# A change to a kernel

A Trainium2 kernel in raw Bass. Each change is traced through the code before it is run; then its result is given, and at the end why.

## The inputs

From the reference program:

~~~python
kernel_name = 'mk_vit_tower_d2_tok_img256_r4_dd1f3c'
~~~

The reference program's inputs, by name, type and shape:

~~~text
x: float32 [8, 3, 128, 128]
L0_tok_conv_w: float32 [64, 3, 16, 16]
L0_tok_conv_b: float32 [64]
L0_tok_ln_w: float32 [64]
L0_tok_ln_b: float32 [64]
L0_tok_qkv_w: float32 [192, 64]
L0_tok_qkv_b: float32 [192]
L0_tok_proj_w: float32 [64, 64]
L0_tok_proj_b: float32 [64]
L0_tok_ff_w1: float32 [256, 64]
L0_tok_ff_b1: float32 [256]
L0_tok_ff_w2: float32 [64, 256]
L0_tok_ff_b2: float32 [64]
L0_attn_Wq: float32 [64, 64]
L0_attn_bq: float32 [64]
L0_attn_Wk: float32 [64, 64]
L0_attn_bk: float32 [64]
L0_attn_Wv: float32 [64, 64]
L0_attn_bv: float32 [64]
L0_ffn_ln1_w: float32 [64]
L0_ffn_ln2_w: float32 [64]
L0_ffn_wq: float32 [64, 64]
L0_ffn_wk: float32 [32, 64]
L0_ffn_wv: float32 [32, 64]
L0_ffn_wo: float32 [64, 64]
L0_ffn_router_w: float32 [8, 64]
L0_ffn_w1: float32 [8, 170, 64]
L0_ffn_w2: float32 [8, 64, 170]
L0_ffn_w3: float32 [8, 170, 64]
L1_attn_Wqkv: float32 [192, 64]
L1_attn_ln1_g: float32 [64]
L1_attn_ln1_b: float32 [64]
L1_attn_W1: float32 [64, 64]
L1_attn_b1: float32 [64]
L1_attn_W2: float32 [64, 64]
L1_attn_b2: float32 [64]
L1_attn_ln2_g: float32 [64]
L1_attn_ln2_b: float32 [64]
L1_ffn_gate_w: float32 [64, 8]
L1_ffn_gate_b: float32 [8]
L1_ffn_w1: float32 [8, 64, 256]
L1_ffn_b1: float32 [8, 256]
L1_ffn_w2: float32 [8, 256, 64]
L1_ffn_b2: float32 [8, 64]
~~~

## The kernel

This version passes the check below. Parts that the changes do not touch are left out, as marked.

~~~python
from contextlib import ExitStack
import numpy as np
import concourse.bass as bass
from concourse import mybir
F32 = mybir.dt.float32
F32R = mybir.dt.float32r
BF16 = mybir.dt.bfloat16
U32 = mybir.dt.uint32
ALU = mybir.AluOpType
ACT = mybir.ActivationFunctionType
AX_X = mybir.AxisListType.X
P = 128
B, D, N = 8, 64, 64
T = B * N
NC = T // P
KC = 3 * 16 * 16 // P
HF = 256
NE = 8
HID = int(8 / 3 * D)
HC = -(-NE * HID // P)
HALF = T // 2
CAP = -(-5 * T // (4 * NE))
NEG = -1e30
COMB_DVE = (1, 2, 3, 4, 5, 7)
COMB_BANK = (1, 7, 0, 2)
NORMS = ["emb", "pre_attn", "pre_ffn", "rms", "pre_l1", "l1a", "l1b", "pre_moe"]
KEEP_CLOCK = {
    ("in_conv", 0): (24, 1),
}
RING = 5
LEAD = 3
LAG = 3
PAT_PARTS = [slice(0, 2), slice(2, 4), slice(4, KC)]
FLOAT_MAX = float(np.finfo(np.float32).max)
INF_TO = 1e4
def layout(parts):
    at, n = {}, 0
    for name, width in parts:
        at[name] = (n, n + width)
        n += width
    return at, n
ROWS, ROWS_N = layout([("ln_w", D), ("ln_b", D), ("pe", D), ("ff_b2", D), ("ln1_g", D), ("ln1_b", D),
                       ("ln2_g", D), ("ln2_b", D)])
COLS, COLS_N = layout([("conv_b", 1), ("ff_b2", 1), ("ln1_w", 1), ("ln2_w", 1), ("moe_b1", 2 * NE)])
# ... lines 45 to 48 left out
CON, CON_N = layout([("ident", P), ("mask8", 8), ("vmask8", D), ("mask4", 4), ("vmask4", D), ("cos", N),
                     ("sin", N), ("causal", N), ("pair", P), ("bm", 72), ("iota8", NE), ("slots", CAP),
                     ("slotid", 1), ("expert", NE), ("both", D)])
def vit_tower(nc: bass.Bass, pat, wconv, rows, cols, w65, w64, ff2, f13, fw2, m1, m2, mb2, con, sel, tri, out):
    with ExitStack() as ctx:
        def sb(name, shape, dt=F32):
            return ctx.enter_context(nc.sbuf_tensor(name, shape, dt))
        def sem(name):
            return ctx.enter_context(nc.semaphore(name))
        ps = ctx.enter_context(nc.psum_tensor("ps", [P, 8, 512], F32))
        rows_s = sb("rows_s", [P, ROWS_N])
        cols_s = sb("cols_s", [P, COLS_N])
        w65_s = sb("w65_s", [D + 1, W65_N])
        w64_s = sb("w64_s", [D, W64_N])
        ff2_s = sb("ff2_s", [P, 2, D])
        fw2s = sb("fw2s", [P, HC, 2, D], F32R)
        m2_s = sb("m2_s", [P, NE, 2, D])
        mb2_s = sb("mb2_s", [CAP, NE, D])
        con_s = sb("con_s", [P, CON_N])
        sel_s = sb("sel_s", [2 * NE, HC * P], F32R)
        tri_s = sb("tri_s", [P, 2, P], BF16)
        def row(name):
            return rows_s[:, ROWS[name][0]:ROWS[name][1]]
        def col(name, n=P):
            return cols_s[0:n, COLS[name][0]:COLS[name][1]]
        def w5(name):
            return w65_s[:, W65[name][0]:W65[name][1]]
        def w4(name):
            return w64_s[:, W64[name][0]:W64[name][1]]
        def con_(name, n=P):
            return con_s[0:n, CON[name][0]:CON[name][1]]
        ident = con_("ident")
        idle = sb("idle", [P, 512], BF16)
        spare = sb("spare", [1, 2])
# ... lines 83 to 88 left out
        def stats_tiles(name):
            return sb(name + "_st", [P, NC, 6]), sb(name + "_mv", [P, NC, 2]), sb(name + "_ve", [P, NC, 2]), \
                sb(name + "_rs", [P, NC, 2])
        ln = {k: stats_tiles(k) for k in NORMS}
        yn = sb("yn", [P, NC, D])
        h0 = sb("h0", [P, NC, D])
# ... lines 95 to 102 left out
        nmx = sb("nmx", [P, NC])
# ... lines 104 to 111 left out
        mx4 = sb("mx4", [P, NC, 4])
# ... lines 113 to 117 left out
        flT = sb("flT", [P, T])
# ... lines 119 to 144 left out
        prob = sb("prob", [P, NC])
# ... lines 146 to 148 left out
        with ExitStack() as first_stages:
            def early(name, shape, dt=F32):
                return first_stages.enter_context(nc.sbuf_tensor(name, shape, dt))
# ... lines 152 to 200 left out
        with ExitStack() as first_experts:
            def moe(name, shape, dt=F32):
                return first_experts.enter_context(nc.sbuf_tensor(name, shape, dt))
# ... lines 204 to 214 left out
        ysum = sb("ysum", [P, NC, D])
        y7 = sb("y7", [P, NC, D])
        finite = sb("finite", [P, NC, D], U32)
        above = sb("above", [P, NC, D])
        below = sb("below", [P, NC, D])
        ynum = sb("ynum", [P, NC, D])
        h6 = sb("h6", [P, NC, D])
        in_conv, in_pat, in_small, in_w, in_big = sem("in_conv"), [sem("in_pat%d" % n) for n in range(len(PAT_PARTS))], \
            sem("in_small"), sem("in_w"), sem("in_big")
        out_stored = sem("out_stored")
        dve_step, act_step, pool_step = sem("dve_step"), sem("act_step"), sem("pool_step")
        S = {}
        for name in """split_down k8_copy q8_copy pT8_act flT hid_dve combT_pool prob idle late_setup hgh hgl setup mconst conv_ps conv_f conv_t h0 h0_ps h0T ff1a_ps g0
            ff2a_ps fT qk8_ps v8_ps k8 k8x v8 s8_ps s8 p8 pT8_ps pT8 o8_ps o8 o8T_ps o8T proj_ps h1 h1T_ps
            h1T ff1b_ps g1 ff2b_ps h2 n2 n2T_ps n2T aqk_ps av_ps aqk av sa_ps sa pa paT_ps paT oa_ps h3 r3
            r3T_ps r3T q4_ps k4_ps v4_ps q4bd k4x v4 s4_ps s4 p4 pT4_ps pT4 o4_ps o4 o4T_ps o4T wo_ps x4 fl
            flT_ps fs rt_ps lse lexp gpart gT_ps gT split a_ps b_ps gc_ps asil sb hgb moe_ps moeT moeTb_ps h4
            x5 x5T_ps x5T lq_ps lkv_ps eq ek phq phk kv_ps kv t5_ps y5 x1 x1T_ps x1T l1h_ps g5 l1y_ps y6 x7
            x7T_ps x7T g_ps lse1 lex1 oh1b cum_ps disp bufT_ps bufT code cod_ps codb combT hid_ps hid y_ps
            ybs comb_ps h6 variance rstd""".split():
            S[name] = sem(name)
        block = ctx.enter_context(nc.Block())
        def norm_count(name, h):
            return 2 * NORMS.index(name) + h + 1
        def half(h):
            return slice(h * HALF, (h + 1) * HALF)
        def chunks(h):
            return slice(2 * h, 2 * h + 2)
        def tok(c):
            return slice(c * P, (c + 1) * P)
        def bank(h, i):
            return ps[:, 4 * h + i, :]
# ... lines 247 to 265 left out
                sp.wait_ge(S["h6"], h + 1)
                sp.dma_start(out.rearrange("(c p) d -> p c d", p=P)[:, chunks(h)], h6[:, chunks(h)]).then_inc(
                    out_stored, 16)
            sp.wait_ge(out_stored, 32)
        @block.gpsimd
        def _(pool):
            pool.memset(mhalf[:], -0.5).then_inc(S["mconst"], 1)
            pool.memset(q_bd[:], 0.0)
            pool.memset(q4_bd[:], 0.0).then_inc(S["setup"], 1)
            def rsqrt(name, n):
                for h in range(2):
                    pool.wait_ge(S["variance"], norm_count(name, h))
                    ve, rs = ln[name][2], ln[name][3]
                    pool.tensor_tensor(rs[:, chunks(h), 0:n], ve[:, chunks(h), 0:n],
                                       mhalf[:, 0:2 * n].rearrange("p (c n) -> p c n", n=n),
                                       ALU.pow).then_inc(S["rstd"], 1)
            pool.wait_ge(S["mconst"], 1)
            rsqrt("emb", 1)
            pool.wait_ge(in_big, 16 * 7)
            pool.tensor_copy(sel_s[:], sel_f[:])
            pool.tensor_copy(tri_s[:], tri_f[:]).then_inc(S["split"], 1)
            pool.wait_ge(S["split"], 2)
            for j in range(2):
                pool.tensor_tensor(f13l[:, j], f13_s[:, j], f13h[:, j], ALU.subtract)
            pool.wait_ge(S["split_down"], 1)
            pool.tensor_tensor(fw2s[:, :, 1], fw2_s[:], fw2s[:, :, 0], ALU.subtract)
            pool.tensor_tensor(m1l[:], m1_s[:], m1h[:], ALU.subtract).then_inc(S["split"], 1)
            rsqrt("pre_attn", 1)
            rsqrt("pre_ffn", 2)
            rsqrt("rms", 1)
            pool.memset(v1[:], 0.0).then_inc(S["late_setup"], 1)
            for n, tile in enumerate((x1T, g5, x7T)):
                pool.wait_ge(S["late_setup"], n + 1)
                pool.memset(tile[D:D + 1, :], 1.0).then_inc(S["late_setup"], 1)
            pool.wait_ge(S["late_setup"], 4)
            for i in range(HC):
                pool.wait_ge(S["hgh"], i + 1)
                if i >= RING:
                    pool.wait_ge(S["moe_ps"], i - RING + 1)
                pool.tensor_tensor(hgs[:, i % RING, 1], hgb[:, i % RING], hgs[:, i % RING, 0],
                                   ALU.subtract).then_inc(S["hgl"], 1)
            rsqrt("pre_l1", 1)
            rsqrt("l1a", 1)
            rsqrt("l1b", 1)
            rsqrt("pre_moe", 1)
            pool.wait_ge(S["codb"], 1)
            for e in range(NE):
                if e not in COMB_DVE:
                    pool.tensor_scalar(combT[:, e], codb[:], con_("slotid", CAP), float(128 * e), ALU.subtract,
                                       ALU.is_equal).then_inc(S["combT_pool"], 1)
        @block.vector
        def _(dve):
            steps = [0]
            def link(ins):
                steps[0] += 1
                ins.then_inc(dve_step, 1)
                dve.wait_ge(dve_step, steps[0])
            def stats(name, src, h, eps):
                st, mv_, ve, _ = ln[name]
                for c in range(2 * h, 2 * h + 2):
                    last = dve.bn_stats(st[:, c, :], src[:, c - 2 * h, :])
                link(last)
                for c in range(2 * h, 2 * h + 2):
                    last = dve.bn_aggr(mv_[:, c, :], st[:, c, :])
                link(last)
                dve.tensor_scalar(ve[:, chunks(h), 0:1], mv_[:, chunks(h), 1:2], eps, None,
                                  ALU.add).then_inc(S["variance"], 1)
            def mean(name, c):
                return ln[name][1][:, c, 0:1]
            def rstd(name, c, i=0):
                return ln[name][3][:, c, i:i + 1]
            dve.memset(spare[:], 0.0)
            dve.memset(idle[:], 0.0).then_inc(S["idle"], 1)
            for tile in (h0T, fT, o8T):
                dve.memset(tile[D:D + 1, :], 1.0)
            dve.memset(v8[:, :, :, 16:18], 0.0)
            link(dve.memset(v4[:, :, :, 32:34], 0.0))
            for i in range(2):
                dve.memset(v8[i * N:(i + 1) * N, :, :, 16 + i:17 + i], 1.0)
                last = dve.memset(v4[i * N:(i + 1) * N, :, :, 32 + i:33 + i], 1.0)
            last.then_inc(S["setup"], 1)
            dve.wait_ge(in_small, 32)
            link(dve.tensor_tensor(lnb_pe[:], row("ln_b"), row("pe"), ALU.add))
            for h in range(2):
                dve.wait_ge(S["conv_t"], h + 1)
                stats("emb", bank(h, 1)[:, 0:P].rearrange("p (c d) -> p c d", c=2), h, 1e-5)
            for h in range(2):
                dve.wait_ge(S["rstd"], norm_count("emb", h))
                for c in range(2 * h, 2 * h + 2):
                    src = bank(h, 1)[:, (c % 2) * D:(c % 2 + 1) * D]
                    last = dve.scalar_tensor_tensor(yn[:, c, :], src, mean("emb", c), row("ln_w"), ALU.subtract,
                                                    ALU.mult)
                link(last)
                for c in range(2 * h, 2 * h + 2):
                    last = dve.scalar_tensor_tensor(h0[:, c, :], yn[:, c, :], rstd("emb", c), lnb_pe[:], ALU.mult,
                                                    ALU.add)
                last.then_inc(S["h0"], 1)
            dve.wait_ge(S["setup"], 2)
            for h in range(2):
                dve.wait_ge(S["k8_copy"], h + 1)
                dve.tensor_tensor(k8x[:, chunks(h)],
                                  k8[:, chunks(h), :].unsqueeze(2).to_broadcast([P, 2, 8, N]),
# ... lines 368 to 385 left out
            for c in range(NC):
# ... lines 387 to 389 left out
                dve.tensor_tensor(o8[:, c, :].rearrange("p (g i d) -> p g i d", g=4, i=2),
                                  src[:, :, 0:16].rearrange("p g (i d) -> p g i d", i=2),
                                  ri8[:, c].unsqueeze(3).to_broadcast([P, 4, 2, 8]), ALU.mult).then_inc(S["o8"], 1)
            for h in range(2):
                dve.wait_ge(S["proj_ps"], h + 1)
                dve.tensor_tensor(h1[:, chunks(h)], bank(h, 1)[:, 0:P].rearrange("p (c d) -> p c d", c=2),
                                  h0[:, chunks(h)], ALU.add).then_inc(S["h1"], 1)
            for h in range(2):
                dve.wait_ge(S["h1"], h + 1)
# ... lines 399 to 405 left out
            for h in range(2):
                dve.wait_ge(S["rstd"], norm_count("pre_attn", h))
                for c in range(2 * h, 2 * h + 2):
                    last = dve.tensor_scalar(n2[:, c], h2[:, c], mean("pre_attn", c), rstd("pre_attn", c),
                                             ALU.subtract, ALU.mult)
                last.then_inc(S["n2"], 1)
            for h in range(2):
                dve.wait_ge(S["av_ps"], h + 1)
                dve.tensor_copy(av[:, chunks(h)], bank(h, 3)[:, 0:P].rearrange("p (c d) -> p c d", c=2)).then_inc(
                    S["av"], 1)
            for h in range(2):
                dve.wait_ge(S["sa_ps"], h + 1)
                for c in range(2 * h, 2 * h + 2):
                    last = dve.scalar_tensor_tensor(sa[:, c], bank(h, 0)[:, (c % 2) * P:(c % 2 + 1) * P],
                                                    float(D) ** -0.5, con_("pair"), ALU.mult, ALU.add)
                link(last)
                dve.tensor_reduce(nmx[:, chunks(h)], sa[:, chunks(h)], AX_X, ALU.max, negate=True).then_inc(S["sa"], 1)
            for h in range(2):
                dve.wait_ge(S["paT_ps"], h + 1)
                dve.tensor_copy(paT[:, chunks(h)], bank(h, 1)[:, 0:2 * P].rearrange("p (c d) -> p c d", c=2)).then_inc(
                    S["paT"], 1)
            for h in range(2):
                dve.wait_ge(S["pa"], 2 * h + 2)
                link(dve.reciprocal(ria[:, chunks(h)], suma[:, chunks(h)]))
                dve.wait_ge(S["oa_ps"], h + 1)
                for c in range(2 * h, 2 * h + 2):
                    last = dve.scalar_tensor_tensor(h3[:, c], bank(h, 2)[:, (c % 2) * D:(c % 2 + 1) * D],
                                                    ria[:, c:c + 1], h2[:, c], ALU.mult, ALU.add)
                last.then_inc(S["h3"], 1)
            for h in range(2):
# ... lines 436 to 440 left out
                for c in range(2 * h, 2 * h + 2):
                    last = dve.bn_aggr(mv_[:, c, :], st[:, c, :])
                link(last)
                dve.tensor_scalar(ve[:, chunks(h), 0:1], mv_[:, chunks(h), 1:2], 1e-5, None, ALU.add)
                dve.tensor_scalar(ve[:, chunks(h), 1:2], mv_[:, chunks(h), 1:2], 1.0 + 1e-6, 1e-11, ALU.mult,
                                  ALU.add).then_inc(S["variance"], 1)
            for h in range(2):
                dve.wait_ge(S["rstd"], norm_count("pre_ffn", h))
                for c in range(2 * h, 2 * h + 2):
                    last = dve.tensor_scalar(r3[:, c], h3[:, c], mean("pre_ffn", c), rstd("pre_ffn", c, 1),
                                             ALU.subtract, ALU.mult)
                last.then_inc(S["r3"], 1)
                for c in range(2 * h, 2 * h + 2):
                    last = dve.tensor_scalar(x3[:, c], h3[:, c], mean("pre_ffn", c), rstd("pre_ffn", c),
                                             ALU.subtract, ALU.mult)
                link(last)
            for h in range(2):
                for w, ready in ((0, "q4_ps"), (1, "k4_ps")):
                    dve.wait_ge(S[ready], h + 1)
                    src = bank(h, w).rearrange("p (r c i t) -> p r c i t", r=2, c=2, i=2)
                    for i in range(2):
                        rr = slice(i * D, (i + 1) * D)
                        dve.tensor_tensor(rope[rr, w, chunks(h), 0, :], src[rr, 0, :, i, :],
                                          con_s[rr, CON["cos"][0]:CON["cos"][1]].unsqueeze(1).to_broadcast([D, 2, N]),
                                          ALU.mult)
# ... lines 466 to 475 left out
                    else:
                        link(dve.tensor_tensor(k4[:, chunks(h)], rope[:, 1, chunks(h), 0, :],
                                               rope[:, 1, chunks(h), 1, :], ALU.add))
                        dve.tensor_tensor(k4x[:, chunks(h)],
                                          k4[:, chunks(h), :].unsqueeze(2).to_broadcast([P, 2, 4, N]),
                                          con_("mask4").unsqueeze(1).unsqueeze(3).to_broadcast([P, 2, 4, N]),
                                          ALU.mult).then_inc(S["k4x"], 1)
                dve.wait_ge(S["v4_ps"], h + 1)
                dve.tensor_tensor(v4[:, 4 * h:4 * h + 4, :, 0:32],
                                  bank(h, 2)[:, 0:4 * D].rearrange("p (b g d) -> p b g d", b=4, g=2),
                                  con_("vmask4").rearrange("p (g d) -> p g d", g=2).unsqueeze(1)
                                  .to_broadcast([P, 4, 2, 32]), ALU.mult).then_inc(S["v4"], 1)
            for c in range(NC):
                dve.wait_ge(S["s4_ps"], 2 * (c // 2) + 2)
                src = bank(c // 2, 3)[:, (c % 2) * 256:(c % 2 + 1) * 256].rearrange("p (g k) -> p g k", g=4)
                link(dve.tensor_tensor(s4[:, c], src, con_("causal").unsqueeze(1).to_broadcast([P, 4, N]), ALU.add))
                link(dve.tensor_reduce(mx4[:, c, :], s4[:, c], AX_X, ALU.max))
                dve.tensor_tensor(s4[:, c], s4[:, c], mx4[:, c, :].unsqueeze(2).to_broadcast([P, 4, N]),
                                  ALU.subtract).then_inc(S["s4"], 1)
            for c in range(NC):
                dve.wait_ge(S["o4_ps"], 2 * (c // 2) + 2)
                src = bank(c // 2, 1)[:, (c % 2) * 68:(c % 2 + 1) * 68].rearrange("p (g d) -> p g d", g=2)
                link(dve.reciprocal(ri4[:, c], src[:, :, 32:34]))
                dve.tensor_tensor(o4[:, c, :].rearrange("p (g i d) -> p g i d", g=2, i=2),
                                  src[:, :, 0:32].rearrange("p g (i d) -> p g i d", i=2),
                                  ri4[:, c].unsqueeze(3).to_broadcast([P, 2, 2, 16]), ALU.mult).then_inc(S["o4"], 1)
            for h in range(2):
                dve.wait_ge(S["wo_ps"], h + 1)
                link(dve.tensor_tensor(x4[:, chunks(h)], bank(h, 3)[:, 0:P].rearrange("p (c d) -> p c d", c=2),
                                       x3[:, chunks(h)], ALU.add))
# ... lines 506 to 514 left out
                dve.scalar_tensor_tensor(ve[:, chunks(h), 0], mv_[:, chunks(h), 1], 1e-6,
                                         ve[:, chunks(h), 1], ALU.add, ALU.add).then_inc(S["variance"], 1)
            for h in range(2):
                dve.wait_ge(S["rstd"], norm_count("rms", h))
                for c in range(2 * h, 2 * h + 2):
                    last = dve.tensor_scalar(fl[:, c], x4[:, c].unsqueeze(1).to_broadcast([P, 2, D]),
                                             rstd("rms", c), None, ALU.mult)
                last.then_inc(S["fl"], 1)
            for h in range(2):
                dve.wait_ge(S["flT_ps"], h + 1)
                dve.tensor_scalar(flT[:, half(h)], bank(h, 0)[:, 0:HALF], col("ln2_w"), None, ALU.mult).then_inc(
                    S["flT"], 1)
            for h in range(2):
                dve.wait_ge(S["flT"], h + 1)
                link(dve.tensor_copy(fs[:, half(h)], flT[:, half(h)]))
                dve.tensor_tensor(fs[D:P, half(h)], flT[D:P, half(h)], fs[D:P, half(h)],
# ... lines 531 to 553 left out
            def product(i):
                dve.wait_ge(S["asil"], i + 1)
                dve.wait_ge(S["b_ps"], i + 1)
                if i >= RING:
                    dve.wait_ge(S["hgl"], i - RING + 1)
                dve.tensor_tensor(hgb[:, i % RING], asil[:, i % 2], ps[:, (3, 7)[i % 2], :],
                                  ALU.mult).then_inc(S["sb"], 1)
# ... lines 561 to 576 left out
            for h in range(2):
                dve.wait_ge(S["rstd"], norm_count("pre_l1", h))
                for c in range(2 * h, 2 * h + 2):
                    last = dve.tensor_scalar(x5[:, c], h4[:, c], mean("pre_l1", c), rstd("pre_l1", c),
                                             ALU.subtract, ALU.mult)
                last.then_inc(S["x5"], 1)
            dve.wait_ge(S["late_setup"], 1)
            for i in range(2):
                last = dve.memset(v1[i * N:(i + 1) * N, :, i, D:72], 1.0)
# ... lines 586 to 598 left out
            for h in range(2):
                dve.wait_ge(S["kv_ps"], h + 1)
                dve.tensor_tensor(kv[:, 4 * h:4 * h + 4],
                                  bank(h, 2)[0:D, 0:288].rearrange("p (b d) -> p b d", b=4),
                                  con_("bm", D).unsqueeze(1).to_broadcast([D, 4, 72]), ALU.mult).then_inc(S["kv"], 1)
            for h in range(2):
                cs = chunks(h)
# ... lines 606 to 614 left out
            for h in range(2):
                dve.wait_ge(S["rstd"], norm_count("l1a", h))
                for c in range(2 * h, 2 * h + 2):
                    last = dve.scalar_tensor_tensor(yn5[:, c], y5[:, c], mean("l1a", c), row("ln1_g"),
# ... lines 619 to 631 left out
            for h in range(2):
                cs = chunks(h)
                dve.wait_ge(S["rstd"], norm_count("l1b", h))
                for c in range(2 * h, 2 * h + 2):
                    last = dve.scalar_tensor_tensor(yn6[:, c], y6[:, c], mean("l1b", c), row("ln2_g"),
# ... lines 637 to 643 left out
            for h in range(2):
                cs = chunks(h)
                dve.wait_ge(S["rstd"], norm_count("pre_moe", h))
                for c in range(2 * h, 2 * h + 2):
                    last = dve.tensor_scalar(x7[:, c], h5[:, c], mean("pre_moe", c), rstd("pre_moe", c),
# ... lines 649 to 681 left out
            link(dve.tensor_tensor(codt[:], codt[:], keep[:], ALU.mult))
            dve.tensor_reduce(code[:], codt[:], AX_X, ALU.add).then_inc(S["code"], 1)
            dve.wait_ge(S["lex1"], 2)
            link(dve.tensor_reduce(lsu1[:], lex1[:], AX_X, ALU.add))
            dve.reciprocal(prob[:], lsu1[:]).then_inc(S["prob"], 1)
            dve.wait_ge(S["cod_ps"], 1)
            dve.tensor_copy(codb[:], ps[0:CAP, 3, :]).then_inc(S["codb"], 1)
            dve.wait_ge(S["codb"], 1)
            def slot_columns(eng, e):
                return eng.tensor_scalar(combT[:, e], codb[:], con_("slotid", CAP), float(128 * e), ALU.subtract,
                                         ALU.is_equal)
            def hidden(e):
                dve.wait_ge(S["hid_ps"], e + 1)
                k = COLS["moe_b1"][0] + 2 * e + 1
                dve.tensor_scalar(hid[:, e, 1], ps[:, (2, 6)[e % 2], 0:CAP], cols_s[:, k:k + 1], 0.0, ALU.add,
                                  ALU.max).then_inc(S["hid_dve"], 1)
            for e in range(NE):
                hidden(e)
# ... lines 700 to 724 left out
        def _(act):
            def evac(dst, src, ready, n, done, bias=None):
                act.wait_ge(S[ready], n)
                if bias is None:
                    act.activation(dst, src, ACT.Copy).then_inc(S[done], 1)
                else:
                    act.activation(dst, src, ACT.Identity, bias=bias).then_inc(S[done], 1)
            def load_table(func):
                act.activation(spare[:, 1:2], spare[:, 0:1], func).then_inc(act_step, 1)
                loads[0] += 1
                act.wait_ge(act_step, loads[0])
            loads = [0]
            act.wait_ge(S["idle"], 1)
            load_table(ACT.Gelu_apprx_tanh)
            act.wait_ge(in_conv, 32)
# ... lines 740 to 743 left out
            for h in range(2):
                act.wait_ge(S["ff1a_ps"], h + 1)
                act.activation(g0[:, :, half(h)], bank(h, 3).rearrange("p (j t) -> p j t", j=2),
                               ACT.Gelu_apprx_tanh).then_inc(S["g0"], 1)
            load_table(ACT.Exp)
            for h in range(2):
                evac(fT[0:D, half(h)], bank(h, 0)[0:D, 0:HALF], "ff2a_ps", h + 1, "fT", col("ff_b2", D))
            act.wait_ge(S["setup"], 2)
            for h in range(2):
                act.wait_ge(S["qk8_ps"], h + 1)
                pq = bank(h, 1).rearrange("p (w c i t) -> p w c i t", w=2, c=2, i=2)
                for w, dst in ((1, lambda rr, i: k8[rr, chunks(h), :]),
                               (0, lambda rr, i: q_bd[rr, chunks(h), i * N:(i + 1) * N])):
                    for i in range(2):
                        rr = slice(i * D, (i + 1) * D)
                        last = act.activation(dst(rr, i), pq[rr, w, :, i, :], ACT.Copy)
                    last.then_inc(S["k8_copy" if w else "q8_copy"], 1)
            act.wait_ge(in_big, 16 * 7)
            for j in range(2):
                last = act.activation(f13h[:, j], f13_s[:, j], ACT.Copy)
            last.then_inc(S["split"], 1)
            for c in range(NC):
                act.wait_ge(S["s8"], c + 1)
                act.activation(s8[:, c], s8[:, c], ACT.Exp).then_inc(S["p8"], 1)
            for c in range(1, NC, 2):
                evac(pT8[:, c], bank(c // 2, 2).rearrange("p (g t) -> p g t", g=4), "pT8_ps", c + 1, "pT8_act")
            act.activation(fw2s[:, :, 0], fw2_s[:], ACT.Copy)
            act.activation(m1h[:], m1_s[:], ACT.Copy).then_inc(S["split_down"], 1)
            load_table(ACT.Gelu_apprx_tanh)
            for h in range(2):
                evac(o8T[0:D, half(h)], bank(h, 0)[0:D, 0:HALF], "o8T_ps", h + 1, "o8T")
            for h in range(2):
                evac(h0T[0:D, half(h)], bank(h, 2)[0:D, 0:HALF], "h1T_ps", h + 1, "h1T")
            for h in range(2):
                act.wait_ge(S["ff1b_ps"], h + 1)
                act.activation(g0[:, :, half(h)], bank(h, 3).rearrange("p (j t) -> p j t", j=2),
                               ACT.Gelu_apprx_tanh).then_inc(S["g1"], 1)
            load_table(ACT.Exp)
            for h in range(2):
                evac(fT[0:D, half(h)], bank(h, 1)[0:D, 0:HALF], "n2T_ps", h + 1, "n2T")
            for h in range(2):
                evac(aqk[:, :, half(h)], bank(h, 2)[0:D, :].rearrange("p (w t) -> p w t", w=2), "aqk_ps", h + 1, "aqk")
            for h in range(2):
                act.wait_ge(S["sa"], h + 1)
                for c in range(2 * h, 2 * h + 2):
                    act.activation(sa[:, c], sa[:, c], ACT.Exp, bias=nmx[:, c:c + 1],
                                   accum_out=suma[:, c:c + 1]).then_inc(S["pa"], 1)
            for h in range(2):
                act.wait_ge(S["r3T_ps"], h + 1)
                act.activation(r3T[:, half(h)], bank(h, 3)[0:D, 0:HALF], ACT.Copy,
                               scale=col("ln1_w", D)).then_inc(S["r3T"], 1)
            for c in range(NC):
                act.wait_ge(S["s4"], c + 1)
                act.activation(s4[:, c], s4[:, c], ACT.Exp).then_inc(S["p4"], 1)
            for h in range(2):
                evac(pT4[:, chunks(h)], bank(h, 0).rearrange("p (c g t) -> p c g t", c=2, g=2), "pT4_ps", h + 1, "pT4")
            for h in range(2):
                evac(o4T[:, half(h)], bank(h, 2)[0:D, 0:HALF], "o4T_ps", h + 1, "o4T")
            act.wait_ge(S["lse"], 1)
            act.activation(lexp[:], lse[:], ACT.Exp).then_inc(S["lexp"], 1)
            load_table(ACT.Silu)
            def silu(i):
                act.wait_ge(S["a_ps"], i + 1)
                if i >= 2:
                    act.wait_ge(S["sb"], i - 1)
                act.activation(asil[:, i % 2], ps[:, (0, 4)[i % 2], :], ACT.Silu).then_inc(S["asil"], 1)
            def first_part(i):
                act.wait_ge(S["hgb"], i + 1)
                if i >= RING:
                    act.wait_ge(S["moe_ps"], i - RING + 1)
                act.activation(hgs[:, i % RING, 0], hgb[:, i % RING], ACT.Copy).then_inc(S["hgh"], 1)
            silu(0)
            silu(1)
# ... lines 817 to 826 left out
            for h in range(2):
                act.activation(moeT[:, half(h)], ps[:, 6, half(h)], ACT.Copy).then_inc(S["moeT"], 1)
            for h in range(2):
                evac(x5T[:, half(h)], bank(h, 3)[0:D, 0:HALF], "x5T_ps", h + 1, "x5T")
            for h in range(2):
                act.wait_ge(S["lkv_ps"], h + 1)
                src = bank(h, 1)[:, 0:256].rearrange("p (c w d) -> p c w d", c=2, w=2)[:, :, 0, :]
                act.activation(rk[:, chunks(h)], src, ACT.Relu)
                act.activation(ek[:, chunks(h)], src, ACT.Exp).then_inc(S["ek"], 1)
                act.wait_ge(S["lq_ps"], h + 1)
                act.activation(rq[:, half(h)], bank(h, 0)[0:D, 0:HALF], ACT.Relu)
                act.activation(eq[:, half(h)], bank(h, 0)[0:D, 0:HALF], ACT.Exp).then_inc(S["eq"], 1)
            load_table(ACT.Gelu)
            for h in range(2):
# ... lines 841 to 847 left out
            for h in range(2):
                act.wait_ge(S["lse1"], h + 1)
                act.activation(lex1[:, chunks(h)], lse1[:, chunks(h)], ACT.Exp).then_inc(S["lex1"], 1)
            for i in range(2):
                act.wait_ge(S["bufT_ps"], i + 1)
                act.activation(bufT[:, 4 * i:4 * i + 4], ps[:, (2, 6)[i], 0:4 * CAP].rearrange("p (e s) -> p e s", e=4),
                               ACT.Copy).then_inc(S["bufT"], 1)
            for e in range(NE):
                act.wait_ge(S["hid_ps"], e + 1)
                k = COLS["moe_b1"][0] + 2 * e
                act.activation(hid[:, e, 0], ps[:, (0, 4)[e % 2], 0:CAP], ACT.Relu,
                               bias=cols_s[:, k:k + 1]).then_inc(S["hid"], 1)
        @block.tensor
        def _(pe):
            def flip(dst, src, n=P):
                return pe.transpose(dst, src, con_s[0:n, 0:n])
            def keep_clock(awaited, i):
                n, b = KEEP_CLOCK.get((awaited, i), (0, 0))
                for _ in range(n):
                    pe.matmul(ps[:, b, 0:HALF], idle[:, 0:P], idle[:, 0:HALF], start=True, stop=True)
            pe.wait_ge(S["idle"], 1)
            keep_clock("in_conv", 0)
            pe.wait_ge(in_conv, 32)
            for n, at in enumerate(PAT_PARTS):
                pe.wait_ge(in_pat[n], 16)
                for h in range(2):
# ... lines 874 to 876 left out
                    if at.stop == KC:
                        last.then_inc(S["conv_ps"], 1)
            keep_clock("in_small", 0)
            pe.wait_ge(in_small, 32)
            for h in range(2):
                keep_clock("conv_f", h)
                pe.wait_ge(S["conv_f"], h + 1)
                for c in range(2):
                    last = flip(bank(h, 1)[:, c * D:(c + 1) * D], conv_f[:, tok(2 * h + c)], D)
                last.then_inc(S["conv_t"], 1)
            def rows_to_features(h, b, src, ready, done, need=None):
                keep_clock(ready, h)
                pe.wait_ge(S[ready], need if need else h + 1)
                for c in range(2):
                    last = flip(bank(h, b)[0:D, tok(c)], src[:, 2 * h + c, :])
                last.then_inc(S[done], 1)
# ... lines 893 to 895 left out
            pe.wait_ge(in_w, 48)
            pe.wait_ge(S["setup"], 2)
            def ff1(h, src, ready, done):
                keep_clock(ready, h)
                pe.wait_ge(S[ready], h + 1)
                for j in range(2):
                    last = pe.matmul(bank(h, 3)[:, j * HALF:(j + 1) * HALF], w5("ff1")[:, j * P:(j + 1) * P],
                                     src[:, half(h)], start=True, stop=True)
                last.then_inc(S[done], 1)
            for h in range(2):
                ff1(h, h0T, "h0T", "ff1a_ps")
            for h in range(2):
                keep_clock("g0", h)
                pe.wait_ge(S["g0"], h + 1)
                for j in range(2):
                    last = pe.matmul(bank(h, 0)[0:D, 0:HALF], ff2_s[:, j, :], g0[:, j, half(h)],
# ... lines 912 to 925 left out
            for c in range(NC):
                keep_clock("k8x", c)
                pe.wait_ge(S["k8x"], c // 2 + 1)
                pe.wait_ge(S["q8_copy"], c // 2 + 1)
                pe.matmul(bank(c // 2, (3, 0)[c % 2]), q_bd[:, c, :], k8x[:, c].rearrange("p g k -> p (g k)"),
                          start=True, stop=True).then_inc(S["s8_ps"], 1)
# ... lines 932 to 941 left out
            for c in range(NC):
                keep_clock("pT8", c)
                pe.wait_ge(S["pT8_act"] if c % 2 else S["pT8"], c // 2 + 1)
                pe.wait_ge(S["v8"], c // 2 + 1)
                pe.wait_ge(S["s8"], min(NC, 2 * (c // 2) + 2))
# ... lines 947 to 973 left out
            for h in range(2):
                rows_to_features(h, 1, n2, "n2", "n2T_ps")
            for h in range(2):
                keep_clock("n2T", h)
                pe.wait_ge(S["n2T"], h + 1)
                pe.matmul(bank(h, 2)[0:D, 0:HALF], w5("aq"), fT[:, half(h)], start=True, stop=True)
                pe.matmul(bank(h, 2)[0:D, HALF:T], w5("ak"), fT[:, half(h)], start=True,
                          stop=True).then_inc(S["aqk_ps"], 1)
                for c in range(2):
                    last = pe.matmul(bank(h, 3)[:, c * D:(c + 1) * D], fT[:, tok(2 * h + c)], w5("av"),
                                     start=True, stop=True)
                last.then_inc(S["av_ps"], 1)
            for h in range(2):
                keep_clock("aqk", h)
                pe.wait_ge(S["aqk"], h + 1)
                for c in range(2):
                    last = pe.matmul(bank(h, 0)[:, c * P:(c + 1) * P], aqk[:, 0, tok(2 * h + c)],
                                     aqk[:, 1, tok(2 * h + c)], start=True, stop=True)
                last.then_inc(S["sa_ps"], 1)
            for h in range(2):
                keep_clock("pa", h)
                pe.wait_ge(S["pa"], 2 * h + 2)
                for c in range(2):
                    last = flip(bank(h, 1)[:, c * P:(c + 1) * P], sa[:, 2 * h + c, :])
                last.then_inc(S["paT_ps"], 1)
            for h in range(2):
                keep_clock("paT", h)
                pe.wait_ge(S["paT"], h + 1)
                pe.wait_ge(S["av"], h + 1)
                for c in range(2):
# ... lines 1004 to 1009 left out
                keep_clock("r3T", h)
                pe.wait_ge(S["r3T"], h + 1)
                for w, (a, b, done) in enumerate((("fq", "fqr", "q4_ps"), ("fk", "fkr", "k4_ps"))):
                    pe.matmul(bank(h, w)[:, 0:HALF], w4(a), r3T[:, half(h)], start=True, stop=True)
                    pe.matmul(bank(h, w)[:, HALF:T], w4(b), r3T[:, half(h)], start=True,
                              stop=True).then_inc(S[done], 1)
                for b in range(4):
                    t0 = h * HALF + b * N
                    for i in range(2):
                        last = pe.matmul(bank(h, 2)[i * N:(i + 1) * N, b * D:(b + 1) * D], r3T[:, t0:t0 + N],
                                         w4("fv"), start=True, stop=True)
                last.then_inc(S["v4_ps"], 1)
            for c in range(NC):
                keep_clock("k4x", c)
                pe.wait_ge(S["k4x"], c // 2 + 1)
                pe.matmul(bank(c // 2, 3)[:, (c % 2) * 256:(c % 2 + 1) * 256], q4_bd[:, c, :],
                          k4x[:, c].rearrange("p g k -> p (g k)"), start=True, stop=True).then_inc(S["s4_ps"], 1)
            for h in range(2):
                for c in range(2 * h, 2 * h + 2):
                    keep_clock("p4", c)
                    pe.wait_ge(S["p4"], c + 1)
                    for g in range(2):
                        at = (c % 2) * 256 + g * P
                        last = flip(bank(h, 0)[:, at:at + P],
                                    s4[:, c].rearrange("p g k -> p (g k)")[:, g * P:(g + 1) * P])
                last.then_inc(S["pT4_ps"], 1)
            for c in range(NC):
                keep_clock("pT4", c)
                pe.wait_ge(S["pT4"], c // 2 + 1)
# ... lines 1039 to 1060 left out
            keep_clock("fs", 0)
            pe.wait_ge(S["flT"], 2)
            for c in range(NC):
                last = pe.matmul(ps[:, 1, c * NE:(c + 1) * NE], flT[0:D, tok(c)], w4("router"), start=True, stop=True)
# ... lines 1065 to 1068 left out
            def up(i):
                if i >= 2:
                    pe.wait_ge(S["asil"], i - 1)
                    pe.wait_ge(S["sb"], i - 1)
                for j, b, done in ((0, (0, 4)[i % 2], "a_ps"), (1, (3, 7)[i % 2], "b_ps")):
                    pe.matmul(ps[:, b, :], f13h[:, j, i * P:(i + 1) * P], fs[:], start=True, stop=False)
                    pe.matmul(ps[:, b, :], f13l[:, j, i * P:(i + 1) * P], fs[:], start=False,
                              stop=True).then_inc(S[done], 1)
            def gates(i):
                if i >= 2:
                    pe.wait_ge(S["hgb"], i - 1)
                pe.matmul(ps[:, (1, 5)[i % 2], :], sel_s[:, i * P:(i + 1) * P], gT[:], start=True,
                          stop=True).then_inc(S["gc_ps"], 1)
# ... lines 1082 to 1092 left out
            def down(i):
                pe.wait_ge(S["hgl"], i + 1)
                both = fw2s[:, i].rearrange("p w d -> p (w d)")
                pe.matmul(ps[:, 6, :], both, hgs[:, i % RING, 0], start=(i == 0), stop=False)
                pe.matmul(ps[:, 6, :], both, hgs[:, i % RING, 1], start=False,
                          stop=(i == HC - 1)).then_inc(S["moe_ps"], 1)
# ... lines 1099 to 1141 left out
            keep_clock("late_setup", 0)
            pe.wait_ge(S["late_setup"], 4)
            for h in range(2):
                rows_to_features(h, 0, x1, "x1", "x1T_ps")
# ... lines 1146 to 1190 left out
            def outputs(e):
                pe.wait_ge(S["hid"], e + 1)
                pe.wait_ge(S["hid_dve"], e + 1)
                for j in range(2):
                    last = pe.matmul(ps[0:CAP, (5, 3)[e // 4], (e % 4) * D:(e % 4 + 1) * D], hid[:, e, j],
                                     m2_s[:, e, j, :], start=(j == 0), stop=(j == 1))
                if e % 4 == 3:
                    last.then_inc(S["y_ps"], 1)
# ... lines 1199 to 1227 left out
def constants():
    f = np.float32
    con = np.zeros((P, CON_N), f)
    def put(name, a):
        a = np.asarray(a, f)
        con[:a.shape[0], CON[name][0]:CON[name][1]] = a
# ... lines 1234 to 1253 left out
    put("iota8", np.tile(np.arange(NE), (P, 1)))
    put("slots", np.tile(np.arange(1, CAP + 1), (P, 1)))
    put("slotid", np.arange(1, P + 1)[:, None])
    put("expert", np.tile(128 * np.arange(NE) + 0, (P, 1)))
    expert = np.minimum(np.arange(HC * P) // HID, NE - 1)
    sel = np.tile(expert[None] == np.arange(NE)[:, None], (2, 1)).astype(f)
# ... lines 1260 to 1264 left out
    return con, sel, tri, np.tile(pe, (2, 1))
def kernel(**inputs):
# ... lines 1267 to 1273 left out
    def bcast(v):
        return np.broadcast_to(v[None], (P, D))
# ... lines 1276 to 1278 left out
    cols = np.concatenate([np.tile(a["L0_tok_conv_b"], 2)[:, None], np.tile(a["L0_tok_ff_b2"], 2)[:, None],
                           np.tile(a["L0_ffn_ln1_w"], 2)[:, None], np.tile(a["L0_ffn_ln2_w"], 2)[:, None],
                           a["L1_ffn_b1"].reshape(NE * 2, P).T], 1)
    def with_bias(w, b):
        return np.concatenate([w, b[None]], 0)
# ... lines 1284 to 1303 left out
    def stacked(w):
        w = np.pad(w.reshape(NE * HID, D).T, ((0, 0), (0, pad)))
        return np.concatenate([w, w], 0)
# ... lines 1307 to 1309 left out
    m1 = np.tile(a["L1_ffn_w1"].transpose(1, 0, 2), (2, 1, 1))
# ... lines 1311 to 1316 left out
    for name, v in sent.items():
        v = np.ascontiguousarray(v)
        arrays[f"in_{name}"] = v
        args[name] = nc.dram_tensor(f"in_{name}", v.shape, mybir.dt.from_np(v.dtype), kind="ExternalInput").ap()
    args["out"] = nc.dram_tensor("out_0", (T, D), F32, kind="ExternalOutput").ap()
# ... lines 1322 to 1325 left out
~~~

## The check

Each version is built for the chip and then run in the instruction-level simulator with its race detector on. The run must end, and the outputs must be finite and agree with the reference within bounds. A version can fail by a data race, a semaphore race, a deadlock, NaN or inf, wrong values, a read of memory that it has not written, or a refusal by the build. The simulator fills memory that was never written with NaN and refuses most reads of bytes that still belong to an earlier tile.

## Change 1, to the kernel above

~~~diff
--- before.py
+++ after.py
@@ -275,7 +275,11 @@
             def rsqrt(name, n):
                 for h in range(2):
                     pool.wait_ge(S["variance"], norm_count(name, h))
-                    ve, rs = ln[name][2], ln[name][3]
+                    mv_, ve, rs = ln[name][1:4]
+                    if name not in ("pre_ffn", "rms"):
+                        pool.tensor_scalar(rs[:, chunks(h), 0:1], mv_[:, chunks(h), 1:2], 1e-5, -0.5, ALU.add,
+                                           ALU.pow).then_inc(S["rstd"], 1)
+                        continue
                     pool.tensor_tensor(rs[:, chunks(h), 0:n], ve[:, chunks(h), 0:n],
                                        mhalf[:, 0:2 * n].rearrange("p (c n) -> p c n", n=n),
                                        ALU.pow).then_inc(S["rstd"], 1)
@@ -321,15 +325,13 @@
                 ins.then_inc(dve_step, 1)
                 dve.wait_ge(dve_step, steps[0])
             def stats(name, src, h, eps):
-                st, mv_, ve, _ = ln[name]
+                st, mv_ = ln[name][0:2]
                 for c in range(2 * h, 2 * h + 2):
                     last = dve.bn_stats(st[:, c, :], src[:, c - 2 * h, :])
                 link(last)
                 for c in range(2 * h, 2 * h + 2):
                     last = dve.bn_aggr(mv_[:, c, :], st[:, c, :])
-                link(last)
-                dve.tensor_scalar(ve[:, chunks(h), 0:1], mv_[:, chunks(h), 1:2], eps, None,
-                                  ALU.add).then_inc(S["variance"], 1)
+                last.then_inc(S["variance"], 1)
             def mean(name, c):
                 return ln[name][1][:, c, 0:1]
             def rstd(name, c, i=0):
~~~

### Trace

1. Hunks in order.
   - Hunk 1, Pool `rsqrt`: it unpacks `mv_, ve, rs = ln[name][1:4]`. For every name but "pre_ffn" and "rms", one `pool.tensor_scalar` reads `mv_[:, chunks(h), 1:2]`, adds 1e-5, raises to -0.5, writes `rs[:, chunks(h), 0:1]` and increments `rstd`. The other two names keep the old `tensor_tensor`.
   - Hunk 2, DVE `stats`: it drops the link after `bn_aggr` and the `tensor_scalar` into `ve`. The second `bn_aggr` increments `variance`. `eps` is no longer used.

2. Unpacking. `stats_tiles` returns `_st`, `_mv`, `_ve`, `_rs`, so `[1:4]` gives mv, ve, rs in that order. In `stats`, `[0:2]` gives st, mv. Every printed use of a name inside those bodies is bound.

3. Does `variance` keep its counts? Each `stats` call still increments once. "emb" gives 1 and 2 and "pre_attn" 3 and 4. "pre_ffn" is written inline with its own increment (5, 6) and "rms" is inline too (7, 8), and neither changes. The last name, "pre_moe", has index 7 and gives 15 and 16. All increments remain on DVE, in program order, and Pool waits for 1, 2, 3, 4 and so on in the same order. `rstd` still gets one increment per half from Pool.

4. Does one increment cover both `bn_aggr` writes? For h=0 they write `mv_[:, 0, :]` and `mv_[:, 1, :]`; only the second increments. The Trainium skill, in its PSUM Buffer page, describes the VectorE queue as strict FIFO and says that engine-attached updates fire on completion. The skill's VectorE page adds that the next operation does not start until the pipe empties, with an exception for instructions that are not held. Both stand in the VectorE queue, so the increment comes from the later member of an in-order pair. The kernel's `last.then_inc(S["n2"], 1)` group has the same shape. The first write is covered for the cross-engine reader.

5. The removed link took away a wait on `dve_step`. Who read `mv_` behind it? The deleted `tensor_scalar` did, and it is gone. The other DVE reader is `mean(name, c)`. In "emb" it follows `dve.wait_ge(S["rstd"], norm_count("emb", h))`. That count comes from a Pool instruction issued after `pool.wait_ge(S["variance"], ...)`, so the chain is `bn_aggr` complete, Pool, `rstd`, DVE. The same wait stands before the `mean` uses of pre_attn, pre_l1, l1a, l1b and pre_moe.

6. Is `st` still safe? `link(last)` after `bn_stats` remains, so `bn_aggr` reads landed data. `link` counts its own calls, so one call fewer keeps `steps[0]` and `dve_step` equal. Half 1 uses st and mv chunks 2 and 3.

7. Could DVE overwrite `mv_` while Pool reads it? Pool at h=0 reads chunks 0 and 1, bytes 0 to 15 of a 32-byte row. DVE at h=1 writes bytes 16 to 31. Each name owns its tile, so nothing rewrites chunk 0.

8. Who now needs `ve`? "pre_ffn" writes both columns inline before `variance`, and "rms" writes column 0 inline and takes column 1 from a left-out line. Pool reads `ve` only for these two. For the other names `ve` has neither writer nor reader in the printed lines, so no unwritten bytes are fetched.

9. Operand legality on Pool. Both operands are SBUF F32, [128, 2, 1] with matching shapes and partitions; no PSUM is touched. "emb" statistics come from PSUM through DVE, but `mv_` is SBUF. Pool already runs a two-operation `tensor_scalar` (`ALU.subtract, ALU.is_equal`) and already evaluates `ALU.pow`. Immediates are plain floats. `mhalf` stays in use for pre_ffn (n=2) and rms.

10. Pool neighbours. Consecutive Q7 cores are not fenced, yet the new instruction reads only what DVE wrote, behind the `variance` wait, and writes its own partitions of `rs`. No following Pool instruction reads `rs`.

11. Values. Before: (var + eps) in fp32, stored, then pow -0.5. Now: the same add and pow in one instruction. For "emb", `stats("emb", ..., 1e-5)` matches the literal. Would another eps differ? The calls for pre_attn and the later norms are left out. The only other printed LayerNorm epsilon, the inline 1e-5 for pre_ffn, agrees. Variance is non-negative, so the base is at least 1e-5 and no NaN arises.

12. Does the removed wait protect something unrelated, such as a tile written between `stats` and a later read? In the printed lines, every consumer sits behind its own semaphore, and the `rstd` wait still proves everything before the second `bn_aggr`. Left-out stretches cannot be judged.

13. Weighing. No fault follows from the printed lines. The riskiest new access is Pool's direct read of `mv_` with no DVE link before it; `last.then_inc(S["variance"], 1)` with `pool.wait_ge(S["variance"], norm_count(name, h))` closes it. The residual doubt is an unseen epsilon or the builder's view of `pow` as second operation. The forecast is a pass.

Verdict before the run: it passes the check (chance of passing: 88 in 100).

### Result

The version was refused by the build.

~~~text
AssertionError: tensor_scalar on nc.gpsimd: op0=add and op1=pow must each be one of bypass, add, subtract, mult, max, min, is_equal, is_gt, is_ge, is_le, is_lt, the Pool engine's TENSOR_SCALAR op set (neuron-cc: NCC_IXCG966 "Instruction engine check failed (Pool)"; a bit-vector op pair is a Vector-engine-only form there, NCC_IBIR766). not_equal and the bit-vector ops run on nc.vector.tensor_scalar; divide, pow, mod and abs_max on neither engine's tensor_scalar
  line 1324, in kernel: vit_tower(nc, **args)
  line 270, in vit_tower: @block.gpsimd
  line 287, in _: rsqrt("emb", 1)
  line 280, in rsqrt: pool.tensor_scalar(rs[:, chunks(h), 0:1], mv_[:, chunks(h), 1:2], 1e-5, -0.5, ALU.add,
~~~

## Trying a fix

The build stops at `rsqrt("emb", 1)`, the first call. The Pool `tensor_scalar` accepts neither `pow` as op0 nor as op1, and change 1 passes `ALU.add, ALU.pow` in the new branch. The existing `ALU.subtract, ALU.is_equal` pair is inside the allowed set, and the kernel's other `ALU.pow` stands in a Pool `tensor_tensor`, a different form. Moving the fused instruction to DVE would not help, since the message bars `pow` there too. A repair has to keep the epsilon add on Pool but raise to -0.5 through the `tensor_tensor` with `mhalf`. The add can write `ve`, which DVE no longer writes for these names. The power then reads what Pool has just written, so a completion wait is needed; `pool_step` is declared and unused in the printed lines.

~~~diff
--- before.py
+++ after.py
@@ -273,4 +273,5 @@
             pool.memset(q_bd[:], 0.0)
             pool.memset(q4_bd[:], 0.0).then_inc(S["setup"], 1)
+            pool_steps = [0]
             def rsqrt(name, n):
                 for h in range(2):
@@ -278,7 +279,8 @@
                     mv_, ve, rs = ln[name][1:4]
                     if name not in ("pre_ffn", "rms"):
-                        pool.tensor_scalar(rs[:, chunks(h), 0:1], mv_[:, chunks(h), 1:2], 1e-5, -0.5, ALU.add,
-                                           ALU.pow).then_inc(S["rstd"], 1)
-                        continue
+                        pool.tensor_scalar(ve[:, chunks(h), 0:1], mv_[:, chunks(h), 1:2], 1e-5, None,
+                                           ALU.add).then_inc(pool_step, 1)
+                        pool_steps[0] += 1
+                        pool.wait_ge(pool_step, pool_steps[0])
                     pool.tensor_tensor(rs[:, chunks(h), 0:n], ve[:, chunks(h), 0:n],
                                        mhalf[:, 0:2 * n].rearrange("p (c n) -> p c n", n=n),
~~~

Pool's `tensor_scalar` now carries only `add`, and the power uses the `tensor_tensor` form that the kernel already built. The six names give twelve `pool_step` increments, each awaited before `ve` is read, while `rstd` keeps one increment per half. The new risks are a left-out user of `pool_step` and an epsilon other than 1e-5 in a left-out `stats` call. The refusal may also have hidden a race on `mv_`, but each printed reader has its wait, so a pass is likely. Chance of passing: 87 in 100.

The patched version passed the check.

The pass confirms that Pool builds and runs the add into `ve` and the power from it; the patched version was not run on a chip. The patch cures the fault and keeps the DVE add and its `link` out of `stats`. It gives up the single fused instruction. That a repair "has to keep the epsilon add on Pool" holds only for the aim of the change: the first kernel does this add on DVE and builds. That "a completion wait is needed" was not tested by a run: no run left the `pool_step` wait out.

## Why change 1 failed

Legality is decided per engine and per instruction form, and the rule comes from the build's message: the set for a Pool `tensor_scalar` holds `ALU.add` but not `ALU.pow`. Before the change, DVE did the add and Pool took the power with `tensor_tensor`, so no `tensor_scalar` carried `ALU.pow`. No semaphore order or value enters into it.

On a chip. The build refuses this version, so no program exists and nothing reaches a chip.

The trace in hindsight. Step 9 went wrong. It joined two facts: "Pool already runs a two-operation `tensor_scalar` (`ALU.subtract, ALU.is_equal`) and already evaluates `ALU.pow`". Neither shows that pow is legal inside a Pool `tensor_scalar`, so legality was carried across instruction forms without a check.

The printed code held a warning: the passing kernel splits the work into a DVE add and a Pool `tensor_tensor` pow, and spends a whole tile `mhalf` on the constant -0.5, where an immediate would be simpler. That hints at the restriction but does not prove it; the op set itself is stated only by the message.

Step 13 did name the doubt, "the builder's view of `pow` as second operation", then left it as a residue behind a semaphore chain that was never the risk. Its other doubt, an unseen epsilon, did not matter to the check: the patched version uses the literal 1e-5 for all six names and passed. The `variance` counts of step 3 and the `rstd` chain of step 5 hold, and the patched version still relies on both.

To carry over. When a change moves an ALU op into another instruction form, check that op for that form and engine; a `tensor_tensor` with `ALU.pow` does not license `ALU.pow` in Pool's `tensor_scalar`. A constant tile where an immediate would do is a reason to ask.
